# A change to a kernel

A Trainium2 kernel in Tile. Each change is traced through the code before it is run; then its result is given, and at the end why.

## The inputs

From the reference program:

~~~python
kernel_name = 'mk_adj_preln_d2_adj_512_bb5bd6'
~~~

The reference program's inputs, by name, type and shape:

~~~text
x: float32 [64, 256, 512]
adj: float32 [64, 256, 256]
L0_gnn_Wq_w: float32 [512, 512]
L0_gnn_Wq_b: float32 [512]
L0_gnn_Wk_w: float32 [512, 512]
L0_gnn_Wk_b: float32 [512]
L0_gnn_Wv_w: float32 [512, 512]
L0_gnn_Wv_b: float32 [512]
L1_gnn_W: float32 [512, 512]
L1_gnn_b: float32 [512]
~~~

## The kernel

This version passes the check below.

~~~python
from contextlib import ExitStack
import concourse.bass as bass
import concourse.tile as tile
from concourse import mybir
from concourse.bass import ts
from concourse.masks import make_identity
from concourse._compat import with_exitstack
F32 = mybir.dt.float32
AF = mybir.ActivationFunctionType
ALU = mybir.AluOpType
AX = mybir.AxisListType
@with_exitstack
def kernel_body(
    ctx: ExitStack,
    tc: tile.TileContext,
    x: bass.AP,
    adj: bass.AP,
    wq: bass.AP,
    bq: bass.AP,
    wk: bass.AP,
    bk: bass.AP,
    wv: bass.AP,
    bv: bass.AP,
    w1: bass.AP,
    b1: bass.AP,
    out: bass.AP,
):
    nc = tc.nc
    P = 128
    B, N, D = x.shape
    G = 2
    NP = B // G
    NB = N // P
    Q = 32
    NQ = P // Q
    TB = G * NB
    NT = G * N
    DC = D // P
    HD = D // 2
    EPS = 1e-5
    A11, A12, A22, S1, S2, S3, S4 = range(7)
    const = ctx.enter_context(tc.tile_pool(name="const", bufs=1))
    xp = ctx.enter_context(tc.tile_pool(name="xp", bufs=2))
    hp = ctx.enter_context(tc.tile_pool(name="hp", bufs=3))
    ap = ctx.enter_context(tc.tile_pool(name="ap", bufs=2))
    p1 = ctx.enter_context(tc.tile_pool(name="p1", bufs=1))
    p2 = ctx.enter_context(tc.tile_pool(name="p2", bufs=2))
    sm = ctx.enter_context(tc.tile_pool(name="sm", bufs=4))
    dr = ctx.enter_context(tc.tile_pool(name="dr", bufs=2, space=bass.MemoryType.DRAM))
    ps_m = ctx.enter_context(tc.tile_pool(name="ps_m", bufs=6, space=bass.MemoryType.PSUM))
    ps_k = ctx.enter_context(tc.tile_pool(name="ps_k", bufs=1, space=bass.MemoryType.PSUM))
    x_tiles, a_tiles, q_tiles = {}, {}, {}
    sub, add, mult = ALU.subtract, ALU.add, ALU.mult
    def of_graph(tile_, g):
        return tile_.rearrange("p (nb g) k -> p g nb k", g=G)[:, g]
    def in_dram(t, p, g):
        return t[G * p + g].rearrange("(nb p) k -> p nb k", p=P)
    def load_x(p):
        x_tiles[p] = xp.tile([P, TB, D], F32, tag="x", name=f"x_{p}")
        for g in range(G):
            nc.sync.dma_start(of_graph(x_tiles[p], g), in_dram(x, p, g))
    feats = {}
    def load_features(p):
        feats[p] = hp.tile([P, TB, D], F32, tag="h", name=f"h_a{p}")
        for g in range(G):
            nc.sync.dma_start(of_graph(feats[p], g), in_dram(x, p, g))
    def load_a(p):
        a_tiles[p] = ap.tile([P, TB, N], F32, tag="a", name=f"a_{p}")
        for g in range(G):
            nc.sync.dma_start(of_graph(a_tiles[p], g), in_dram(adj, p, g))
    def load_blocks(p):
        q_tiles[p] = p1.tile([P, NB, G * N // Q, Q], F32, tag="aq", name=f"aq_{p}")
        blocks = adj[G * p : G * p + G].rearrange(
            "g (j c) (kt i r) -> i c kt (g j) r", c=Q, i=NQ, r=Q
        )
        for i in range(NQ):
            nc.sync.dma_start(q_tiles[p][i * Q : (i + 1) * Q], blocks[i])
    wk_rows = p1.tile([P, DC, D], F32, tag="gT", name="wk_rows")
    wq_w1 = p1.tile([P, 7, 2, HD], F32, tag="yS", name="wq_w1")
    wq_rows = wq_w1[:, 0:DC].rearrange("p c h d -> p c (h d)")
    w1_21 = wq_w1[:, DC]
    wv_blocks = p2.tile([P, DC, D], F32, tag="hT", name="wv_blocks")
    w1_set = const.tile([P, 7, 2, HD], F32, tag="w1", name="w1_set")
    b_qk = const.tile([P, 2, DC], F32, tag="b_qk", name="b_qk")
    bqT, bkT = b_qk[:, 0], b_qk[:, 1]
    b1_all = const.tile([P, D], F32, tag="b1", name="b1_all")
    nc.gpsimd.dma_start(bqT, bq.rearrange("(c p) -> p c", p=P))
    nc.gpsimd.dma_start(bkT, bk.rearrange("(c p) -> p c", p=P))
    for first, count, half in ((0, 2, 0), (2, 2, 0), (0, 4, 1)):
        rows, cols = slice(first * P, (first + count) * P), ts(half, HD)
        for eng, tile_, w in ((nc.sync, wk_rows, wk), (nc.scalar, wq_rows, wq)):
            eng.dma_start(
                tile_[:, first : first + count, cols],
                w[rows, cols].rearrange("(c p) d -> p c d", p=P),
            )
    load_features(0)
    load_a(0)
    load_features(1)
    wv_view = wv.rearrange("(j c) (dc i r) -> i c dc j r", c=Q, i=NQ, r=Q)
    for i in range(NQ):
        nc.sync.dma_start(
            wv_blocks[i * Q : (i + 1) * Q].rearrange("p dc (j r) -> p dc j r", r=Q), wv_view[i]
        )
    load_a(1)
    def load_the_rest():
        load_features(2)
        w1_view = w1.rearrange("(j t p) (i f) -> i j p t f", p=P, t=2, f=HD)
        nc.sync.dma_start(w1_set[:, A11], w1_view[0, 0])
        nc.sync.dma_start(w1_set[:, A12], w1_view[0, 1])
        nc.sync.dma_start(w1_21, w1_view[1, 0])
        nc.sync.dma_start(w1_set[:, A22], w1_view[1, 1])
        load_blocks(0)
        load_x(0)
        spread_degrees(0)
        load_x(1)
        nc.sync.dma_start(b1_all, b1.partition_broadcast(P))
    ones_sq = const.tile([P, P], F32, tag="ones_sq", name="ones_sq")
    nc.vector.memset(ones_sq, 1.0)
    ident = const.tile([P, P], F32, tag="ident", name="ident")
    make_identity(nc, ident)
    minus_half = const.tile([P, TB], F32, tag="mhalf", name="minus_half")
    nc.gpsimd.memset(minus_half, -0.5)
    m_set = const.tile([P, 7, 2, HD], F32, tag="m", name="m_set")
    v_set = const.tile([P, 7, 2, HD], F32, tag="wv", name="v_set")
    gb = const.tile([P, DC], F32, tag="gb", name="gb")
    c_all = ps_k.tile([P, D], F32, tag="c", name="c_all")
    b1_row = ps_k.tile([P, D], F32, tag="b1_row", name="b1_row")
    s0 = const.tile([P, 1], F32, tag="s0", name="s0")
    def weight_steps(w, w21, eng=nc.vector):
        return [
            lambda: eng.tensor_tensor(w[:, S1], w21, w[:, A22], add),
            lambda: eng.tensor_tensor(w[:, S2], w[:, S1], w[:, A11], sub),
            lambda: eng.tensor_tensor(w[:, S3], w[:, A11], w21, sub),
            lambda: eng.tensor_tensor(w[:, S4], w[:, A12], w[:, S2], sub),
        ]
    def weight_sums(w, w21, eng=nc.vector):
        for step in weight_steps(w, w21, eng):
            step()
    def one_by_one(steps, last):
        for step in steps:
            with tc.issue_after(last):
                last = step().ins
        return last
    def half_of(w, w21, i, j):
        return w21 if (i, j) == (1, 0) else w[:, (A11, A12, None, A22)[2 * i + j]]
    def run_in():
        pm = ps_m.tile([P, P], F32, tag="pm", name="pm_run_in")
        for _ in range(10):
            in_order(pm, ones_sq, ones_sq, start=True, stop=True)
    def merge_query_key(behind_rows, behind_turns):
        m21 = p1.tile([P, 2, HD], F32, tag="A1", name="m21")
        for half, dcs in ((0, (0, 1)), (1, (0, 1)), (0, (2, 3)), (1, (2, 3))):
            pm = {
                dc: ps_m.tile([P, HD], F32, tag="pm", name=f"pm_mT_{dc}_{half}") for dc in dcs
            }
            for ocs in ((0, 1), (2, 3)):
                for dc in dcs:
                    for oc in ocs:
                        in_order(
                            pm[dc],
                            wq_rows[:, oc, ts(dc, P)],
                            wk_rows[:, oc, ts(half, HD)],
                            start=oc == 0,
                            stop=oc == DC - 1,
                        )
            for dc in dcs:
                to = half_of(m_set, m21, half, dc // 2)[:, dc % 2, :]
                if dc < 2 or half == 0:
                    with tc.issue_after(behind_rows):
                        behind_rows = nc.scalar.copy(to, pm[dc]).ins
                else:
                    with tc.issue_after(behind_turns):
                        behind_turns = nc.vector.tensor_copy(to, pm[dc]).ins
        return weight_steps(m_set, m21), behind_rows, behind_turns
    def weighted_rows(w, b, three, one):
        more = p1.tile([P, DC - 1, D], F32, tag=three, name=f"wr_{three}")
        acc = p1.tile([P, D], F32, tag=one, name=f"wr_{one}")
        parts_ = [acc] + [more[:, i] for i in range(DC - 1)]
        for oc in range(DC):
            last = nc.scalar.mul(parts_[oc], w[:, oc, :], b[:, oc : oc + 1])
        for oc in range(1, DC):
            added = nc.gpsimd.tensor_tensor(acc, acc, parts_[oc], add)
        return acc, last.ins, added.ins
    def bias_products():
        bb = const.tile([P, DC], F32, tag="bb", name="bb")
        nc.vector.tensor_tensor(bb, bqT, bkT, mult)
        bs = const.tile([P, 1], F32, tag="bs", name="bs")
        nc.vector.tensor_reduce(bs, bb, AX.X, add)
        return bs, *weighted_rows(wk_rows, bqT, "vS", "A0")
    def bias_terms(bs, g_rows):
        pc = ps_m.tile([P, DC + 1], F32, tag="pm", name="pc_gb")
        for dc in range(DC):
            in_order(
                pc[:, dc : dc + 1], g_rows[:, ts(dc, P)], ones_sq[:, 0:1], start=True, stop=True
            )
        in_order(pc[:, DC : DC + 1], ones_sq, bs, start=True, stop=True)
        nc.vector.tensor_copy(gb, pc[:, 0:DC])
        nc.vector.tensor_copy(s0, pc[:, DC : DC + 1])
    def query_row(c_rows):
        in_order(c_all, ones_sq, c_rows, start=True, stop=True)
    v21 = p1.tile([P, 2, HD], F32, tag="U3", name="v21")
    def value_weight_steps():
        return [
            lambda half=half, dc=dc: nc.vector.transpose(
                half_of(v_set, v21, half, dc // 2)[:, dc % 2, :], wv_blocks[:, dc, ts(half, HD)]
            )
            for half in range(2)
            for dc in range(DC)
        ]
    norms, deg, ds, terms, blocks, hTs, parts, second, sides = ({} for _ in range(9))
    flats, gTs, query_parts, weights, row_sums, turned, wTs, weight_parts, value_parts, aTs = (
        {} for _ in range(10)
    )
    measured, offsets = [], []
    last_product = [None]
    def in_order(*args, **kwargs):
        with tc.issue_after(last_product[0]) if last_product[0] else ExitStack():
            last_product[0] = nc.tensor.matmul(*args, **kwargs).ins
    def inverse_root(src, plus, name, tag="ir_r"):
        s = sm.tile([P, TB], F32, tag="ir_s", name=f"irs_{name}")
        nc.gpsimd.tensor_scalar(s, src, plus, None, add)
        r = sm.tile([P, TB], F32, tag=tag, name=f"irr_{name}")
        nc.gpsimd.tensor_tensor(r, s, minus_half, ALU.pow)
        return r
    def scale_offset(xt, name, order, scale=None):
        mv = sm.tile([P, TB, 2], F32, tag="mv", name=f"mv_{name}")
        for t in order:
            st = sm.tile([P, 6], F32, tag="st", name=f"st_{name}_{t}")
            nc.vector.bn_stats(st, xt[:, t, :])
            last = nc.vector.bn_aggr(mv[:, t, :], st)
        measured.append(last.ins)
        rd = inverse_root(mv[:, :, 1], EPS, name)
        if scale is not None:
            rs = sm.tile([P, TB], F32, tag="rs", name=f"rs_{name}")
            nc.gpsimd.tensor_tensor(rs, rd, scale, mult)
            rd = rs
        nm = sm.tile([P, TB], F32, tag="nm", name=f"nm_{name}")
        nc.gpsimd.tensor_scalar(nm, mv[:, :, 0], -1.0, None, mult)
        nb = sm.tile([P, TB], F32, tag="nb", name=f"nb_{name}")
        offsets.append(nc.gpsimd.tensor_tensor(nb, nm, rd, mult).ins)
        return rd, nb
    def normed(h, xt, rd, nb):
        for t in range(TB):
            nc.scalar.activation(
                h[:, t, :],
                xt[:, t, :],
                AF.Relu,
                bias=nb[:, t : t + 1],
                scale=rd[:, t : t + 1],
            )
    def measure(p):
        norms[p] = scale_offset(feats[p], f"a{p}", range(TB))
    def norm_features(p):
        normed(feats[p], feats[p], *norms[p])
    def measure_again(p):
        norms[p] = scale_offset(x_tiles[p], f"b{p}", (2, 3, 0, 1), deg[p][0])
    def claim(p):
        second[p] = hp.tile([P, TB, D], F32, tag="h", name=f"h_b{p}")
    def second_norm(p):
        normed(second[p], x_tiles[p], *norms[p])
    def degrees(p):
        sums = sm.tile([P, TB], F32, tag="deg", name=f"deg_{p}")
        measured.append(nc.vector.tensor_reduce(sums, a_tiles[p], AX.X, add).ins)
        d = inverse_root(sums, 1.0, f"d{p}", "d")
        flats[p] = dr.tile([NT], F32, tag="drow", name=f"dflat_{p}")
        nc.sync.dma_start(flats[p].rearrange("(t p) -> p t", p=P), d)
        deg[p] = d, None
    def spread_degrees(p):
        row = p1.tile([P, NT], F32, tag="drow", name=f"drow_{p}")
        nc.sync.dma_start(row, flats[p].partition_broadcast(P))
        deg[p] = deg[p][0], row
    def weigh_degrees(p):
        a, (d, row) = a_tiles[p], deg[p]
        s = sm.tile([P, TB], F32, tag="s", name=f"s_{p}")
        scratch = p1.tile([P, N], F32, tag="ad", name=f"ad_{p}")
        row_of = row.rearrange("p (nb g q) -> p g nb q", g=G, q=P)
        for t in range(TB):
            nc.vector.scalar_tensor_tensor(
                scratch.rearrange("p (nb q) -> p nb q", q=P),
                a[:, t, :].rearrange("p (nb q) -> p nb q", q=P),
                1.0,
                row_of[:, t % G],
                mult,
                mult,
                accum_out=s[:, t : t + 1],
            )
        nc.vector.tensor_tensor(s, s, d, add)
        ds[p] = sm.tile([P, TB], F32, tag="ds", name=f"ds_{p}")
        nc.vector.tensor_tensor(ds[p], s, d, mult)
    def add_graph_bias(p):
        xt = x_tiles[p]
        for t in range(TB):
            nc.vector.scalar_tensor_tensor(
                xt[:, t, :], b1_row, ds[p][:, t : t + 1], xt[:, t, :], mult, add
            )
    def find_terms(p):
        acc = sm.tile([P, TB], F32, tag="ka", name=f"ka_{p}")
        scratch = p1.tile([P, D], F32, tag="gS", name=f"hc_{p}")
        for t in range(TB):
            nc.vector.scalar_tensor_tensor(
                scratch, feats[p][:, t, :], 1.0, c_all, mult, mult, accum_out=acc[:, t : t + 1]
            )
        terms[p] = sm.tile([P, TB], F32, tag="ks", name=f"ks_{p}")
        nc.vector.tensor_scalar(terms[p], acc, s0[:, 0:1], None, add)
    def turn_blocks(p):
        blocks[p] = p1.tile([P, TB, D], F32, tag="hq", name=f"hq_{p}")
        for t in range(TB):
            nc.vector.transpose(blocks[p][:, t, :], feats[p][:, t, :])
    def transpose_features(p):
        hTs[p] = p2.tile([P, DC, NT], F32, tag="hT", name=f"hT_{p}")
        for t in range(TB):
            pt = ps_m.tile([P, DC, P], F32, tag="pm", name=f"pt_h_{p}_{t}")
            for dc in range(DC):
                with tc.issue_after(last_product[0]):
                    turn = nc.tensor.transpose(pt[:, dc, :], feats[p][:, t, ts(dc, P)], ident)
                    last_product[0] = turn.ins
            nc.scalar.copy(hTs[p][:, :, ts(t, P)], pt)
    def move(p, first, last, eng=None):
        if first == 0:
            hTs[p] = p2.tile([P, DC, NT], F32, tag="hT", name=f"hT_{p}")
        src = blocks[p].rearrange("p t (dc j c) -> p j dc t c", j=NQ, c=Q)
        dst = hTs[p].rearrange("p dc (t i c) -> p i dc t c", i=NQ, c=Q)
        for n in range(first, last):
            i, j = n // NQ, n % NQ
            copy = eng.tensor_copy if eng else nc.scalar.copy
            copy(dst[j * Q : (j + 1) * Q, i], src[i * Q : (i + 1) * Q, j])
    def left_sums(eng, parts_, s):
        a11, a12, a21, a22 = parts_
        s1, s2, s4 = (s[:, i] for i in range(3))
        eng.tensor_tensor(s1, a21, a22, add)
        eng.tensor_tensor(s2, s1, a11, sub)
        eng.tensor_tensor(a21, a11, a21, sub)
        last = eng.tensor_tensor(s4, a12, s2, sub)
        if eng is nc.gpsimd:
            read(last)
        return a11, a12, a22, s1, s2, a21, s4
    def right_steps(eng, parts_, t):
        b11, b12, b21, b22 = parts_
        t1, t2, t4 = (t[:, i] for i in range(3))
        return (b11, b21, b22, t1, t2, b12, t4), [
            lambda: eng.tensor_tensor(t1, b12, b11, sub),
            lambda: eng.tensor_tensor(t2, b22, t1, sub),
            lambda: eng.tensor_tensor(b12, b22, b12, sub),
            lambda: eng.tensor_tensor(t4, b21, t2, sub),
        ]
    def right_sums(eng, parts_, t):
        named, steps = right_steps(eng, parts_, t)
        for step in steps:
            last = step()
        if eng is nc.gpsimd:
            read(last)
        return named
    def halves(tile_):
        return [tile_[:, 2 * i : 2 * i + 2, ts(n, N)] for i in range(2) for n in range(2)]
    def feature_steps(p):
        hS = p1.tile([P, 3, 2, N], F32, tag="hS", name=f"hS_{p}")
        parts[p], steps = right_steps(nc.vector if p < 2 else nc.gpsimd, halves(hTs[p]), hS)
        return steps
    def find_feature_sums(p):
        for step in feature_steps(p):
            last = step()
        if p >= 2:
            read(last)
    def find_query_sums(p):
        gS = p1.tile([P, 3, 2, N], F32, tag="gS", name=f"gS_{p}")
        a11, a21, a12, a22 = halves(gTs[p])
        query_parts[p] = left_sums(nc.vector, (a11, a12, a21, a22), gS)
    def scale_weights(p, eng=None):
        rs = sm.tile([P, TB], F32, tag="rsum", name=f"rsum_{p}")
        nc.vector.reciprocal(rs, row_sums[p])
        for t in range(TB):
            row = weights[p][:, t // G, t % G]
            if eng:
                eng.tensor_scalar(row, row, rs[:, t : t + 1], None, mult)
            else:
                nc.scalar.mul(row, row, rs[:, t : t + 1])
    def turn_weights(p):
        turned[p] = p1.tile([P, NB, G, NB, P], F32, tag="gS", name=f"eq_{p}")
        for qb in range(NB):
            nc.vector.transpose(
                turned[p][:, qb].rearrange("p g kb k -> p (g kb k)"),
                weights[p][:, qb].rearrange("p g kb k -> p (g kb k)"),
            )
    def move_weights(p, first, last, eng=None):
        if first == 0:
            wTs[p] = p1.tile([P, NB, G, NB, P], F32, tag="wT", name=f"wT_{p}")
        src = turned[p].rearrange("p qb g kb (j c) -> p j (qb g kb) c", c=Q)
        dst = wTs[p].rearrange("p qb g kb (i c) -> p i (qb g kb) c", c=Q)
        for n in range(first, last):
            i, j = n // NQ, n % NQ
            copy = eng.tensor_copy if eng else nc.scalar.copy
            copy(dst[j * Q : (j + 1) * Q, i], src[i * Q : (i + 1) * Q, j])
    def find_weight_sums(p):
        wS = p1.tile([P, 3, G, P], F32, tag="wS", name=f"wS_{p}")
        quarters = [wTs[p][:, qb, :, kb, :] for qb in range(NB) for kb in range(NB)]
        weight_parts[p] = left_sums(nc.gpsimd, quarters, wS)
    def find_value_sums(p):
        b11, b21, b22, t1, t2, t3, t4 = value_parts[p]
        nc.gpsimd.tensor_tensor(t2, b22, t1, sub)
        read(nc.gpsimd.tensor_tensor(t4, b21, t2, sub))
    last_sums = []
    def turn_adjacency(p):
        if p < NP - 1:
            aTs[p] = p1.tile([P, NB, G, N], F32, tag="aT", name=f"aT_{p}")
        else:
            place = p2.tile([P, DC, NT], F32, tag="hT", name=f"aT_{p}")
            aTs[p] = place[:, 0:NB].rearrange("p nb (g q) -> p nb g q", g=G)
            last_sums.append(place[:, NB:DC].rearrange("p c (t g k) -> p (c t) g k", g=G, k=P))
        for kt in range(NB):
            nc.vector.transpose(
                aTs[p][:, kt].rearrange("p g q -> p (g q)"),
                q_tiles[p][:, kt].rearrange("p j r -> p (j r)"),
            )
        if p + 1 < NP:
            load_blocks(p + 1)
    def add_selves(p):
        aT = aTs[p]
        for kt in (1, 0):
            diag = aT[:, kt, :, ts(kt, P)]
            nc.gpsimd.tensor_tensor(
                diag, diag, ident.unsqueeze(1).broadcast_to([P, G, P]), add
            )
    def find_adjacency_sums(p, selves=True):
        aT = aTs[p]
        if selves:
            add_selves(p)
        if p < NP - 1:
            aS = p1.tile([P, 3, G, P], F32, tag="aS", name=f"aS_{p}")
        else:
            aS = last_sums[0]
        quarters = [aT[:, j, :, ts(i, P)] for j in range(2) for i in range(2)]
        sides[p] = right_sums(nc.gpsimd, quarters, aS)
    def find_node_sums(p):
        h = second[p]
        hbS = p1.tile([P, 3, G, HD], F32, tag="hbS", name=f"hbS_{p}")
        a11, a12, a21, a22 = (
            h[:, j * G : j * G + G, ts(i, HD)] for i in range(2) for j in range(2)
        )
        eng = nc.gpsimd if p < NP - 2 else nc.vector
        second[p] = left_sums(eng, (a11, a12, a21, a22), hbS)
    def add_value_bias(p):
        nc.gpsimd.dma_start(
            x_tiles[p],
            bv.partition_broadcast(P).unsqueeze(1).broadcast_to([P, TB, D]),
            accum_op=add,
        )
    v = const.tile([P, TB, D], F32, tag="v", name="v")
    last_read = {}
    def read(ins):
        last_read[ins.ins.engine] = ins.ins
        return ins
    def temp(tag, name):
        return p1.tile([P, 2, HD], F32, tag=tag, name=f"{tag}_{name}")
    def products(name, shape, left_of, right_of, inner):
        banks = {}
        def product(bank, left, right, start=False):
            if start:
                banks[bank] = ps_m.tile(shape, F32, tag="pm", name=f"pm_{name}_{bank}")
            for r in range(2):
                for k in range(inner):
                    in_order(
                        banks[bank][:, r],
                        left_of(left, r, k),
                        right_of(right, r, k),
                        start=start and r == 0 and k == 0,
                        stop=r == 1 and k == inner - 1,
                        skip_group_check=True,
                    )
            return banks[bank]
        return product
    def query_stage(p):
        b11, b21, b22, t1, t2, t3, t4 = parts[p]
        gT = p1.tile([P, DC, NT], F32, tag="gT", name=f"gT_{p}")
        gTs[p] = gT
        product = products(
            f"g_{p}",
            [P, 2, HD],
            lambda w, r, k: m_set[:, w, k, ts(r, P)],
            lambda part, r, k: part[:, k, :],
            2,
        )
        a, u2, u3 = (temp(tag, f"g{p}") for tag in ("A1", "U2", "U3"))
        pm = {}
        def bias(i, r):
            return gb[:, 2 * i + r : 2 * i + r + 1]
        def block(i, n):
            return gT[:, 2 * i : 2 * i + 2, ts(n, N)]
        def corner(i, n, bank, more):
            for r in range(2):
                read(
                    nc.vector.scalar_tensor_tensor(
                        block(i, n)[:, r, :], bank[:, r, :], bias(i, r), more[:, r, :], add, add
                    )
                )
        def p_1():
            pm["chain"] = product(0, A11, b11, True)
            read(nc.scalar.copy(a, pm["chain"]))
        def p_5():
            pm["rest"] = product(2, S1, t1, True)
        def p_6():
            product(0, S2, t2)
            read(nc.scalar.copy(u2, pm["chain"]))
        def p_2():
            corner(0, 0, product(1, A12, b21, True), a)
        def p_7():
            product(0, S3, t3)
            read(nc.scalar.copy(u3, pm["chain"]))
            corner(1, 1, pm["rest"], u3)
        def p_4():
            product(0, A22, t4)
            for r in range(2):
                read(
                    nc.scalar.activation(
                        block(1, 0)[:, r, :], pm["chain"][:, r, :], AF.Identity, bias=bias(1, r)
                    )
                )
        def p_3():
            product(2, S4, b22)
            corner(0, 1, pm["rest"], u2)
        return {1: p_1, 2: p_2, 3: p_3, 4: p_4, 5: p_5, 6: p_6, 7: p_7}
    def value_stage(p):
        b11, b21, b22, t1, t2, t3, t4 = parts[p]
        product = products(
            f"v_{p}",
            [P, 2, HD],
            lambda part, r, k: part[:, k, ts(r, P)],
            lambda w, r, k: v_set[:, w, k, :],
            2,
        )
        pm, t = {}, {}
        vS = p1.tile([P, 3, G, HD], F32, tag="vS", name=f"vS_{p}")
        def block(i, n):
            return v[:, 2 * n : 2 * n + 2, ts(i, HD)]
        value_parts[p] = (
            *(block(0, 0), block(0, 1), block(1, 1)), *(vS[:, 0], vS[:, 1], block(1, 0), vS[:, 2])
        )
        def p_1():
            pm["chain"] = product(0, b11, A11, True)
            t["a"] = temp("A0", f"v{p}")
            read(nc.scalar.copy(t["a"], pm["chain"]))
        def p_5():
            pm["rest"] = product(2, t1, S1, True)
        def p_6():
            product(0, t2, S2)
            t["u2"] = temp("U2", f"v{p}")
            read(nc.scalar.copy(t["u2"], pm["chain"]))
        def p_2():
            side = product(1, b21, A12, True)
            read(nc.vector.tensor_tensor(block(0, 0), side, t["a"], add))
        def p_7():
            product(0, t3, S3)
            u3 = temp("A1", f"v{p}")
            read(nc.scalar.copy(u3, pm["chain"]))
            read(nc.vector.tensor_tensor(block(1, 1), pm["rest"], u3, add))
        def p_4():
            product(0, t4, A22)
            read(nc.vector.tensor_tensor(vS[:, 0], pm["chain"], block(0, 0), sub))
            read(nc.vector.tensor_tensor(block(1, 0), block(1, 1), pm["chain"], sub))
        def p_3():
            product(2, b22, S4)
            read(nc.vector.tensor_tensor(block(0, 1), pm["rest"], t["u2"], add))
        return {1: p_1, 2: p_2, 3: p_3, 4: p_4, 5: p_5, 6: p_6, 7: p_7}
    def score_stage(p):
        a11, a12, a22, s1, s2, s3, s4 = query_parts[p]
        b11, b21, b22, t1, t2, t3, t4 = parts[p]
        e = p1.tile([P, NB, G, NB, P], F32, tag="e", name=f"e_{p}")
        sums = sm.tile([P, TB], F32, tag="esum", name=f"esum_{p}")
        weights[p], row_sums[p] = e, sums
        product = products(
            f"s_{p}",
            [P, G, P],
            lambda part, g, k: part[:, k, ts(g, P)],
            lambda part, g, k: part[:, k, ts(g, P)],
            2,
        )
        pm = {}
        def block(qb, kb):
            return e[:, qb, :, kb, :]
        first, u2, u3, c22 = block(0, 0), block(0, 1), block(1, 0), block(1, 1)
        def exponentials(qb, kb, scores):
            for g in range(G):
                t = qb * G + g
                read(
                    nc.scalar.activation(
                        block(qb, kb)[:, g], scores[:, g], AF.Exp, bias=terms[p][:, t : t + 1]
                    )
                )
        def mask(qb):
            for g in range(G):
                t = qb * G + g
                row = e[:, qb, g].rearrange("p kb k -> p (kb k)")
                read(
                    nc.vector.scalar_tensor_tensor(
                        row, row, 1.0, a_tiles[p][:, t, :], mult, mult, accum_out=sums[:, t : t + 1]
                    )
                )
        def p_1():
            pm[0] = product(0, a11, b11, True)
            read(nc.scalar.copy(first, pm[0]))
        def p_6():
            pm[1] = product(1, s2, t2, True)
            read(nc.vector.tensor_tensor(u2, pm[1], first, add))
        def p_5():
            pm[2] = product(2, s1, t1, True)
        def p_7():
            product(1, s3, t3)
            read(nc.vector.tensor_tensor(u3, pm[1], first, add))
            read(nc.vector.tensor_tensor(c22, pm[2], u3, add))
        def p_2():
            product(0, a12, b21)
            exponentials(0, 0, pm[0])
            exponentials(1, 1, c22)
        def p_4():
            pm[3] = product(3, a22, t4, True)
            read(nc.vector.tensor_tensor(u3, pm[3], u3, add))
            exponentials(1, 0, u3)
        def p_3():
            product(2, s4, b22)
            read(nc.vector.tensor_tensor(u2, pm[2], u2, add))
            exponentials(0, 1, u2)
            mask(1)
            mask(0)
        return {1: p_1, 2: p_2, 3: p_3, 4: p_4, 5: p_5, 6: p_6, 7: p_7}
    def output_stage(p):
        a11, a12, a22, s1, s2, s3, s4 = weight_parts[p]
        b11, b21, b22, t1, t2, t3, t4 = value_parts[p]
        xt = x_tiles[p]
        product = products(
            f"o_{p}",
            [P, G, HD],
            lambda part, g, k: part[:, g, :],
            lambda part, g, k: part[:, g, :],
            1,
        )
        pm = {}
        def block(n, i):
            return xt[:, n * G : n * G + G, ts(i, HD)]
        def into(n, i, bank):
            read(nc.vector.tensor_tensor(block(n, i), bank, block(n, i), add))
        def by_way_of(tag, n, i):
            more = temp(tag, f"o{p}")
            read(nc.scalar.copy(more, pm["chain"]))
            eng = nc.gpsimd if p < NP - 1 else nc.vector
            read(eng.tensor_tensor(block(n, i), block(n, i), more, add))
        def p_1():
            pm["chain"] = product(0, a11, b11, True)
            by_way_of("A0", 0, 0)
        def p_5():
            pm["rest"] = product(2, s1, t1, True)
            into(1, 1, pm["rest"])
        def p_6():
            product(0, s2, t2)
            by_way_of("A1", 0, 1)
        def p_2():
            into(0, 0, product(1, a12, b21, True))
        def p_7():
            product(0, s3, t3)
            by_way_of("U3" if p < NP - 1 else "U2", 1, 1)
        def p_4():
            product(0, a22, t4)
            into(1, 0, pm["chain"])
        def p_3():
            product(2, s4, b22)
            into(0, 1, pm["rest"])
        return {1: p_1, 2: p_2, 3: p_3, 4: p_4, 5: p_5, 6: p_6, 7: p_7}
    def neighbour_stages(p):
        xt, d = x_tiles[p], deg[p][0]
        a11, a12, a22, s1, s2, s3, s4 = second[p]
        c11, c21, c22, u1, u2, u3, u4 = sides[p]
        yS = p1.tile([P, 7, 2, N], F32, tag="yS", name=f"yS_{p}")
        b11, b21, b22, t1, t2, t3, t4 = (yS[:, i] for i in range(7))
        pm, t = {}, {}
        l_banks = {}
        def gather(bank, left, right, start=False):
            if start:
                l_banks[bank] = ps_m.tile([P, 2, G, P], F32, tag="pm", name=f"pm_l_{p}_{bank}")
            for fi in range(2):
                for g in range(G):
                    in_order(
                        l_banks[bank][:, fi, g, :],
                        left[:, g, ts(fi, P)],
                        right[:, g, :],
                        start=start and fi == 0 and g == 0,
                        stop=fi == 1 and g == 1,
                        skip_group_check=True,
                    )
            return l_banks[bank].rearrange("p f g i -> p f (g i)")
        product = products(
            f"w_{p}",
            [P, 2, HD],
            lambda part, r, k: part[:, k, ts(r, P)],
            lambda w, r, k: w1_set[:, w, k, :],
            2,
        )
        def block(i, n):
            return xt[:, n * G : n * G + G, ts(i, HD)]
        def factor(n, r):
            return d[:, n * G + r : n * G + r + 1]
        def into(i, n, bank):
            for r in range(G):
                to = block(i, n)[:, r, :]
                read(
                    nc.vector.scalar_tensor_tensor(
                        to, bank[:, r, :], factor(n, r), to, mult, add
                    )
                )
        def by_way_of(tag, i, n):
            more = temp(tag, f"w{p}")
            for r in range(G):
                read(nc.scalar.mul(more[:, r, :], pm["w"][:, r, :], factor(n, r)))
            read(nc.gpsimd.tensor_tensor(block(i, n), block(i, n), more, add))
        def l_1():
            pm["l"] = gather(0, a11, c11, True)
            read(nc.scalar.copy(b11, pm["l"]))
        def l_2():
            side = gather(1, a12, c21, True)
            read(nc.vector.tensor_tensor(b11, side, b11, add))
        def l_6():
            gather(0, s2, u2)
            t["part"] = temp("U3", f"l{p}")
            read(nc.vector.tensor_tensor(t["part"], pm["l"], b11, sub))
        def l_5():
            pm["rest"] = gather(2, s1, u1, True)
        def l_7():
            gather(0, s3, u3)
            three = temp("A0", f"l{p}")
            read(nc.scalar.copy(three, pm["l"]))
            read(nc.vector.tensor_tensor(b22, pm["rest"], three, add))
            read(nc.gpsimd.tensor_tensor(t2, b22, t["part"], sub))
        def l_4():
            gather(0, a22, u4)
            read(nc.scalar.copy(b21, pm["l"]))
        def l_3():
            gather(2, s4, c22)
            read(nc.vector.tensor_tensor(t2, t2, pm["rest"], sub))
            read(nc.vector.tensor_tensor(t1, pm["rest"], t["part"], add))
            read(nc.gpsimd.tensor_tensor(t3, t2, b11, sub))
            read(nc.gpsimd.tensor_tensor(t4, b21, t2, sub))
        def w_1():
            pm["w"] = product(0, b11, A11, True)
            by_way_of("A1", 0, 0)
        def w_2():
            into(0, 0, product(1, b21, A12, True))
        def w_6():
            product(0, t2, S2)
            by_way_of("U2", 0, 1)
        def w_5():
            pm["w_rest"] = product(2, t1, S1, True)
            into(1, 1, pm["w_rest"])
        def w_7():
            product(0, t3, S3)
            by_way_of("U3", 1, 1)
        def w_3():
            product(2, b22, S4)
            into(0, 1, pm["w_rest"])
        def w_4():
            product(0, t4, A22)
            into(1, 0, pm["w"])
        return (
            {1: l_1, 2: l_2, 3: l_3, 4: l_4, 5: l_5, 6: l_6, 7: l_7},
            {1: w_1, 2: w_2, 3: w_3, 4: w_4, 5: w_5, 6: w_6, 7: w_7},
        )
    def store(p):
        xt = x_tiles[p]
        if p < NP - 1:
            for g in range(G):
                nc.sync.dma_start(in_dram(out, p, g), of_graph(xt, g))
            return
        for i, n in ((0, 0), (1, 1), (0, 1), (1, 0)):
            for g in range(G):
                nc.sync.dma_start(
                    out[G * p + g, n * P : (n + 1) * P, ts(i, HD)], xt[:, n * G + g, ts(i, HD)]
                )
    def run(order, stages, work=None):
        begun = {}
        for token in order.split():
            letter, number = token[0], int(token[1])
            if letter not in begun:
                made = stages[letter]()
                if letter in "lwLW":
                    pair = "lw" if letter in "lw" else "LW"
                    begun[pair[0]], begun[pair[1]] = made
                else:
                    begun[letter] = made
            begun[letter][number]()
            todo = [c for c in (work or {}).get(token, ()) if c[1] < NP]
            if todo:
                with ExitStack() as behind:
                    for ins in last_read.values():
                        behind.enter_context(tc.issue_after(ins))
                    for call, p, *more in todo:
                        call(p, *more)
    def later(stage, p):
        return lambda: stage(p)
    def around(p):
        neighbours = later(neighbour_stages, p)
        return {
            "g": later(query_stage, p + 1),
            "o": later(output_stage, p),
            "v": later(value_stage, p + 1),
            "s": later(score_stage, p + 1),
            "l": neighbours,
            "w": neighbours,
        }
    def work_around(p):
        work = {
            "g1": [(move_weights, p, 8, 16)],
            "g6": [(find_weight_sums, p), (move, p + 2, 0, 4), (claim, p), (load_features, p + 3)],
            "g7": [(move, p + 2, 4, 6)],
            "o5": [(weigh_degrees, p + 1)],
            "o6": [(move, p + 2, 6, 10), (find_terms, p + 2)],
            "o7": [(move, p + 2, 10, 12), (degrees, p + 2), (add_value_bias, p + 1)],
            "v1": [(move, p + 2, 12, 16)],
            "o3": [(find_adjacency_sums, p), (measure_again, p)],
            "v5": [(find_query_sums, p + 1)],
            "v7": [(second_norm, p), (find_node_sums, p)],
            "v3": [(find_value_sums, p + 1)],
            "s3": [(spread_degrees, p + 2), (load_a, p + 3)],
            "l7": [(measure, p + 3)],
            "l4": [(scale_weights, p + 1)],
            "l3": [(find_feature_sums, p + 2)],
            "w2": [(turn_weights, p + 1)],
            "w6": [(norm_features, p + 3)],
            "w5": [(turn_adjacency, p + 1)],
            "w7": [(move_weights, p + 1, 0, 8)],
            "w3": [(turn_blocks, p + 3)],
            "w4": [(add_graph_bias, p), (store, p), (load_x, p + 2)],
        }
        if p == 0:
            work["g6"] = [(find_weight_sums, 0), (claim, 0), (load_features, 3)]
            work["g7"] = []
            work["o5"] = []
            work["o6"] = [(norm_features, 2), (find_terms, 1), (turn_blocks, 2)]
            work["o7"] = [
                (move, 2, 0, 2),
                (degrees, 2),
                (add_value_bias, 1),
            ]
            work["v1"] = [(move, 2, 2, 7)]
            work["v6"] = [(move, 2, 7, 11)]
            work["v7"] = [(move, 2, 11, 16)] + work["v7"]
            work["o3"] = [(add_selves, 0), (measure_again, 0), (find_adjacency_sums, 0, False)]
            work["l6"] = [(weigh_degrees, 1), (spread_degrees, 2), (load_a, 3)]
            work["s3"] = []
        if p == 1:
            work["g2"] = [(find_terms, 2)]
        return work
    run_in()
    bs, g_rows, last_act, last_pool = bias_products()
    with tc.issue_after(last_pool):
        measure(0)
    first_offsets = offsets[-1]
    with tc.issue_after(measured[-1]), tc.issue_after(first_offsets):
        degrees(0)
    with tc.issue_after(measured[-1]), tc.issue_after(last_pool):
        measure(1)
    last_dve = measured[-1]
    m_steps, last_act, last_dve = merge_query_key(last_act, last_dve)
    with tc.issue_after(last_act), tc.issue_after(first_offsets):
        c_rows, last_act, last_pool = weighted_rows(wq_rows, bkT, "hbS", "U2")
    load_the_rest()
    with tc.issue_after(last_act):
        norm_features(0)
        transpose_features(0)
    h_steps = feature_steps(0)
    last_dve = one_by_one(
        m_steps[:3] + h_steps[:3] + [m_steps[3], h_steps[3]]
        + value_weight_steps(),
        last_dve,
    )
    behind = ExitStack()
    behind.enter_context(tc.issue_after(last_dve))
    run(
        "g1 g5 g6 g2 g7 v1 g4 g3 v5 v6 s1 s6 s5 s7 s2 s4 s3 v7 v2 v4 v3",
        {
            "g": later(query_stage, 0),
            "v": later(value_stage, 0),
            "s": later(score_stage, 0),
        },
        {
            "g1": [(norm_features, 1)],
            "g6": [(lambda p: bias_terms(bs, g_rows), 0)],
            "g2": [(lambda p: query_row(c_rows), 0), (lambda p: weight_sums(v_set, v21), 0)],
            "g7": [(find_terms, 0)],
            "g3": [(find_query_sums, 0), (turn_blocks, 1), (degrees, 1)],
            "v5": [(move, 1, 0, 6, nc.gpsimd)],
            "v6": [(move, 1, 6, 8)],
            "s1": [(move, 1, 8, 12), (lambda p: weight_sums(w1_set, w1_21, nc.gpsimd), 0)],
            "s3": [(scale_weights, 0, nc.vector), (turn_weights, 0), (load_a, 2)],
            "v7": [(move, 1, 12, 16), (find_feature_sums, 1), (add_value_bias, 0)],
            "v2": [(move_weights, 0, 0, 8)],
            "v3": [
                (turn_adjacency, 0),
                (weigh_degrees, 0),
                (spread_degrees, 1),
                (measure, 2),
                (find_value_sums, 0),
                (lambda p: nc.scalar.copy(b1_row, b1_all), 0),
            ],
        },
    )
    behind.close()
    for p in range(NP - 2):
        run(
            "g1 g5 g6 g2 g7 o1 o5 g4 o6 g3 o2 o7 v1 o4 o3 v5 v6 v2 v7 s1 s6 v4 s5 v3 s7 "
            "l1 s2 l2 s4 l6 s3 l5 l7 w1 l4 l3 w2 w6 w5 w7 w3 w4",
            around(p),
            work_around(p),
        )
    p = NP - 2
    ends = later(neighbour_stages, NP - 1)
    run(
        "g1 g5 g6 g2 g7 o1 o5 g4 o6 g3 o2 o7 v1 o4 o3 v5 v6 s1 s6 s5 s7 s2 s4 s3 v7 v2 v4 v3 "
        "l1 l2 l6 l5 l7 O1 l4 O5 l3 O6 O2 O7 O3 O4 w1 w2 w6 w5 w7 w3 L1 w4 "
        "L2 L6 L5 L7 W1 L4 L3 W2 W6 W5 W7 W3 W4",
        {**around(p), "O": later(output_stage, NP - 1), "L": ends, "W": ends},
        {
            "g1": [(move_weights, p, 8, 16)],
            "g6": [(find_weight_sums, p)],
            "o5": [(weigh_degrees, p + 1), (turn_adjacency, p + 1)],
            "o7": [(add_value_bias, p + 1)],
            "o3": [(find_adjacency_sums, p), (find_query_sums, p + 1)],
            "s1": [(find_adjacency_sums, p + 1)],
            "s6": [(measure_again, p)],
            "s3": [(scale_weights, p + 1, nc.vector), (turn_weights, p + 1)],
            "v7": [
                (claim, p),
                (second_norm, p),
                (find_node_sums, p),
                (move_weights, p + 1, 0, 8, nc.gpsimd),
            ],
            "v3": [(move_weights, p + 1, 8, 12)],
            "l1": [
                (move_weights, p + 1, 12, 16),
                (find_weight_sums, p + 1),
                (find_value_sums, p + 1),
            ],
            "l3": [(add_graph_bias, p)],
            "O4": [(measure_again, p + 1)],
            "w6": [(claim, p + 1), (second_norm, p + 1), (find_node_sums, p + 1)],
            "w4": [(store, p)],
            "L7": [(add_graph_bias, p + 1)],
            "W4": [(store, p + 1)],
        },
    )
_INS = [
    "x",
    "adj",
    "L0_gnn_Wq_w",
    "L0_gnn_Wq_b",
    "L0_gnn_Wk_w",
    "L0_gnn_Wk_b",
    "L0_gnn_Wv_w",
    "L0_gnn_Wv_b",
    "L1_gnn_W",
    "L1_gnn_b",
]
_OUTS = [((64, 256, 512), "float32")]
def kernel(**inputs):
    import numpy as _np
    import concourse.bacc as _bacc
    import concourse.tile as _tile
    from concourse import mybir as _mybir
    from concourse.bass_utils import run_bass_kernel_spmd as _run
    nc = _bacc.Bacc("TRN2", target_bir_lowering=False, num_devices=1)
    arrays, args = {}, []
    for name in _INS:
        a = _np.ascontiguousarray(inputs[name])
        arrays[f"in_{name}_dram"] = a
        args.append(nc.dram_tensor(f"in_{name}_dram", a.shape, _mybir.dt.from_np(a.dtype), kind="ExternalInput").ap())
    for i, (shape, dtype) in enumerate(_OUTS):
        dt = _mybir.dt.from_np(_np.dtype(dtype))
        args.append(nc.dram_tensor(f"out_{i}_dram", shape, dt, kind="ExternalOutput").ap())
    with _tile.TileContext(nc) as tc:
        kernel_body(tc, *args)
    r = _run(nc, [arrays], core_ids=[0])
    got = tuple(r.results[0][f"out_{i}_dram"] for i in range(len(_OUTS)))
    return got[0]
~~~

## The check

Each version is built for the chip and then run in the instruction-level simulator with its race detector on. The run must end, and the outputs must be finite and agree with the reference within bounds. A version can fail by a data race, a semaphore race, a deadlock, NaN or inf, wrong values, a read of memory that it has not written, or a refusal by the build. The simulator fills memory that was never written with NaN and refuses most reads of bytes that still belong to an earlier tile. Tile gives a tile its slot at its first write; tiles of one tag take their slots in the order in which the code first writes them, while other ready work may be reordered; a deadlock over slots is found when the kernel is built. The race detector takes semaphore waits and drains, with what follows from them, as order. Queue order serves between TensorE's matmuls and transposes, except in the row-tile case below; on another engine it does not order a compute instruction's write after an earlier compute instruction's read, whatever the distance. It also counts as data races, when nothing orders them, two engines on one PSUM bank and 32-partition quadrant, reads included; two matmuls from different row tiles of one tiling mode into one bank and quadrant; and two Pool instructions in which different Q7 cores both read or both write the same 16 partitions, the cores being counted from each operand's start partition. A wait on an engine's compute instruction covers its earlier compute instructions. Most reads of SBUF or PSUM bytes last written under another tensor's name are refused, padding included.

## Change 1, to the kernel above

~~~diff
--- before.py
+++ after.py
@@ -101,14 +101,14 @@
         nc.sync.dma_start(
             wv_blocks[i * Q : (i + 1) * Q].rearrange("p dc (j r) -> p dc j r", r=Q), wv_view[i]
         )
-    load_a(1)
     def load_the_rest():
-        load_features(2)
         w1_view = w1.rearrange("(j t p) (i f) -> i j p t f", p=P, t=2, f=HD)
         nc.sync.dma_start(w1_set[:, A11], w1_view[0, 0])
         nc.sync.dma_start(w1_set[:, A12], w1_view[0, 1])
         nc.sync.dma_start(w1_21, w1_view[1, 0])
         nc.sync.dma_start(w1_set[:, A22], w1_view[1, 1])
+        load_a(1)
+        load_features(2)
         load_blocks(0)
         load_x(0)
         spread_degrees(0)
@@ -172,12 +172,13 @@
                     with tc.issue_after(behind_turns):
                         behind_turns = nc.vector.tensor_copy(to, pm[dc]).ins
         return weight_steps(m_set, m21), behind_rows, behind_turns
-    def weighted_rows(w, b, three, one):
+    def weighted_rows(w, b, three, one, behind=None):
         more = p1.tile([P, DC - 1, D], F32, tag=three, name=f"wr_{three}")
         acc = p1.tile([P, D], F32, tag=one, name=f"wr_{one}")
         parts_ = [acc] + [more[:, i] for i in range(DC - 1)]
         for oc in range(DC):
-            last = nc.scalar.mul(parts_[oc], w[:, oc, :], b[:, oc : oc + 1])
+            with tc.issue_after(behind) if behind else ExitStack():
+                last = nc.scalar.mul(parts_[oc], w[:, oc, :], b[:, oc : oc + 1])
         for oc in range(1, DC):
             added = nc.gpsimd.tensor_tensor(acc, acc, parts_[oc], add)
         return acc, last.ins, added.ins
@@ -430,6 +431,9 @@
             aS = last_sums[0]
         quarters = [aT[:, j, :, ts(i, P)] for j in range(2) for i in range(2)]
         sides[p] = right_sums(nc.gpsimd, quarters, aS)
+    def adjacency_sums_behind(p):
+        with tc.issue_after(offsets[-1]):
+            find_adjacency_sums(p, False)
     def find_node_sums(p):
         h = second[p]
         hbS = p1.tile([P, 3, G, HD], F32, tag="hbS", name=f"hbS_{p}")
@@ -839,7 +843,7 @@
             work["v1"] = [(move, 2, 2, 7)]
             work["v6"] = [(move, 2, 7, 11)]
             work["v7"] = [(move, 2, 11, 16)] + work["v7"]
-            work["o3"] = [(add_selves, 0), (measure_again, 0), (find_adjacency_sums, 0, False)]
+            work["o3"] = [(add_selves, 0), (measure_again, 0), (adjacency_sums_behind, 0)]
             work["l6"] = [(weigh_degrees, 1), (spread_degrees, 2), (load_a, 3)]
             work["s3"] = []
         if p == 1:
@@ -850,14 +854,13 @@
     with tc.issue_after(last_pool):
         measure(0)
     first_offsets = offsets[-1]
-    with tc.issue_after(measured[-1]), tc.issue_after(first_offsets):
+    with tc.issue_after(first_offsets):
+        c_rows, turned_rows, last_pool = weighted_rows(wq_rows, bkT, "hbS", "U2", last_act)
+    with tc.issue_after(measured[-1]), tc.issue_after(last_pool):
         degrees(0)
-    with tc.issue_after(measured[-1]), tc.issue_after(last_pool):
-        measure(1)
-    last_dve = measured[-1]
-    m_steps, last_act, last_dve = merge_query_key(last_act, last_dve)
-    with tc.issue_after(last_act), tc.issue_after(first_offsets):
-        c_rows, last_act, last_pool = weighted_rows(wq_rows, bkT, "hbS", "U2")
+        with tc.issue_after(measured[-1]):
+            measure(1)
+    m_steps, last_act, last_dve = merge_query_key(turned_rows, measured[-1])
     load_the_rest()
     with tc.issue_after(last_act):
         norm_features(0)
@@ -868,6 +871,9 @@
         + value_weight_steps(),
         last_dve,
     )
+    v_steps = weight_steps(v_set, v21)
+    with tc.issue_after(offsets[-1]):
+        weight_sums(w1_set, w1_21, nc.gpsimd)
     behind = ExitStack()
     behind.enter_context(tc.issue_after(last_dve))
     run(
@@ -880,12 +886,12 @@
         {
             "g1": [(norm_features, 1)],
             "g6": [(lambda p: bias_terms(bs, g_rows), 0)],
-            "g2": [(lambda p: query_row(c_rows), 0), (lambda p: weight_sums(v_set, v21), 0)],
+            "g2": [(lambda p: query_row(c_rows), 0), (degrees, 1), (lambda p: [s() for s in v_steps[:2]], 0)],
             "g7": [(find_terms, 0)],
-            "g3": [(find_query_sums, 0), (turn_blocks, 1), (degrees, 1)],
+            "g3": [(find_query_sums, 0), (turn_blocks, 1), (lambda p: [s() for s in v_steps[2:]], 0)],
             "v5": [(move, 1, 0, 6, nc.gpsimd)],
             "v6": [(move, 1, 6, 8)],
-            "s1": [(move, 1, 8, 12), (lambda p: weight_sums(w1_set, w1_21, nc.gpsimd), 0)],
+            "s1": [(move, 1, 8, 12)],
             "s3": [(scale_weights, 0, nc.vector), (turn_weights, 0), (load_a, 2)],
             "v7": [(move, 1, 12, 16), (find_feature_sums, 1), (add_value_bias, 0)],
             "v2": [(move_weights, 0, 0, 8)],
~~~

### Trace

1. Hunks, in order.
 - `load_a(1)` and `load_features(2)` move into `load_the_rest`, after the w1 loads (sync queue; tags "a" and "h").
 - `weighted_rows` gains `behind`, an issue edge for its ScalarE multiplies.
 - New `adjacency_sums_behind` wraps `find_adjacency_sums(p, False)` in `issue_after(offsets[-1])`; "o3" of p = 0 uses it.
 - The prologue now makes `c_rows` (tags "hbS", "U2") before `degrees(0)`, `measure(1)` and `merge_query_key`.
 - `v_steps = weight_steps(v_set, v21)` is built before the run, and the w1 sums move from "s1" to there.
 - `degrees(1)` moves from "g3" to "g2". The four value weight sums split: two at "g2", two at "g3" (tags "wv" and "U3").

2. Loads. Does `a_1` still take a legal slot, and is it loaded before use? Pool `ap` has two buffers; `load_a(0)` comes first and `load_a(1)` second, so both have slots. The first reader of `a_tiles[1]` is `degrees(1)` at "g2", traced after `load_the_rest()`. Tag "h" has three buffers, and h_a0, h_a1, h_a2 keep their order. `spread_degrees(0)` needs `flats[0]`, which `degrees(0)` sets, and that call still precedes `load_the_rest()`. This place closes.

3. The moved `c_rows`. Are its sources written? `wq_rows` is loaded on the scalar queue and `bkT` on gpsimd, both earlier in the code. Its multiplies follow `last_act`, the last multiply of `g_rows`, and its Pool adds follow `first_offsets`. "hbS" and "U2" have no earlier tile. `c_rows` is read by `query_row` at "g2", while the next U2 tile, u2 of `query_stage(0)`, is first written at "g6".
 Is that a cycle? The u2 copy needs `query_row`'s matmul to be done. In the matmul chain that one follows the g6 products and g2's `product(1, A12, b21, True)`, which uses another bank. None of these needs the u2 copy. The next write of bank 0 is g7's, after `query_row`. No cycle there.

4. `degrees(0)` and `measure(1)` under the new edges. `measured[-1]` is measure(0)'s `bn_aggr` on entry and the row-sum reduction for the inner block; `last_pool` is the last c_rows add. All are traced earlier, so the edges point backward. `merge_query_key(turned_rows, measured[-1])` takes a ScalarE and a VectorE instruction, as its two chains need.

5. w1 sums on Pool before the run. They read `w1_set` A11, A12, A22 and `w1_21`, all loaded in `load_the_rest()`. `w1_21` lies in the yS tile, which stays live until these reads; the next yS tile appears only in `neighbour_stages(0)`. Operands are in SBUF and equal in shape, which Pool accepts. Closed.

6. The split value sums. The list of steps is:
 - step 0: `w[:, S1] = w21 + w[:, A22]`, which reads v21;
 - step 1: S2 = S1 - A11;
 - step 2: `eng.tensor_tensor(w[:, S3], w[:, A11], w21, sub)`, which reads v21;
 - step 3: S4 = A12 - S2.
 Now `v_steps[:2]` sits at "g2" and `v_steps[2:]` at "g3". Are the results there in time? v5 needs S1, v6 needs S2, v7 needs S3, v3 needs S4; the run order begins "g1 g5 g6 g2 g7 v1 g4 g3 v5 v6", so every producer is traced before its consumer. Data order is sound.

7. Is the storage of v21 also sound? `v21 = p1.tile([P, 2, HD], F32, tag="U3", name="v21")`, and `p1` has `bufs=1`. It is first written in `value_weight_steps()`, before the run. The next tile of tag U3 is u3 of `query_stage(0)`: `a, u2, u3 = (temp(tag, f"g{p}") for tag in ("A1", "U2", "U3"))`. Its first write is in p_7, `read(nc.scalar.copy(u3, pm["chain"]))`, at "g7". That slot is freed only when every accessor of v21 is done, and step 2 is one of them. Step 2 is now traced at "g3", later than "g7".

8. Could step 2 be scheduled ahead of g7 and so free the slot? The work of a token is entered under `for ins in last_read.values(): behind.enter_context(tc.issue_after(ins))`. At "g3" the last VectorE entry is the second half of `corner(0, 1, pm["rest"], u2)`, traced by p_3 just before. Step 2 runs on VectorE, so it has an edge behind that corner.
 Follow what the corner needs:
 - it reads bank 2 after `product(2, S4, b22)` of g3;
 - by `in_order` that product follows g4's `product(0, A22, t4)`;
 - g4's product writes bank 0, whose earlier content the u3 copy of g7 must first have read;
 - so the corner comes after the u3 copy.
 The ring is: u3 copy waits for v21's release; the release waits for step 2; step 2 waits for `corner(0, 1)`; the corner waits for g3's matmuls; these wait for g4's matmuls; these wait for the u3 copy.

9. Is any link optional? In the base, all four sums hung on "g2", before "g7", so v21's last reader came ahead of u3. Now the reader is held by an explicit edge, the matmul chain is explicit, and the read-before-overwrite of bank 0 is a tracked dependency. U3 has a single slot. Nothing breaks the ring; no reordering of ready work helps, since none of its members becomes ready.

10. Remaining places. `adjacency_sums_behind` puts right_sums behind the last Pool offset instruction, made by `measure_again(0)` in the same "o3" list; it points backward. `degrees(1)` at "g2" needs only `a_1`, `minus_half` and a `dr` tile. Neither adds a fault.

11. Weighing. One fault, certain on every schedule: the single U3 slot is wanted by u3 at "g7" while v21's last read is pinned behind "g3", which itself needs u3's copy. It is met in scheduling, at the build, ahead of any run. The forecast is a deadlock over slots.

Verdict before the run: it deadlocks (chance of passing: 3 in 100).

### Result

The version deadlocked.

~~~text
DeadlockException: Deadlock detected!
Tile U3_g0_337 (needed by I-388, InstTensorCopy from kernel.py::511) is waiting for a slot of tag 'U3' of pool 'p1' (bufs=1); all of that tag's slots are held by v21_126.
Tile a_2_516 (needed by I-517, InstDMACopy from kernel.py::70) is waiting for a slot of tag 'a' of pool 'ap' (bufs=2); all of that tag's slots are held by a_0_101, a_1_264.
Tile aq_1_565 (needed by I-566, InstDMACopy from kernel.py::77) is waiting for a slot of tag 'aq' of pool 'p1' (bufs=1); all of that tag's slots are held by aq_0_270.
Tile h_a3_639 (needed by I-640, InstDMACopy from kernel.py::66) is waiting for a slot of tag 'h' of pool 'hp' (bufs=3); all of that tag's slots are held by h_a0_98, h_a1_104, h_a2_267.
Tile x_2_1059 (needed by I-1060, InstDMACopy from kernel.py::61) is waiting for a slot of tag 'x' of pool 'xp' (bufs=2); all of that tag's slots are held by x_0_275, x_1_280.
Tile drow_1_579 (needed by I-580, InstDMACopy from kernel.py::271) is waiting for a slot of tag 'drow' of pool 'p1' (bufs=1); all of that tag's slots are held by drow_0_278.
If the tiles on a line above must be live at the same time, raise bufs= for their tag or give some of them another tag.
  line 980, in kernel: with _tile.TileContext(nc) as tc:
~~~

## Trying a fix

Steps 7 and 8 found it: `U3_g0_337`, wanted by the copy I-388, waits for `v21_126`. The repair puts `v_steps[2]`, the last reader of `v21`, back at "g2". The S4 step reads no `v21` and can stay at "g3", so the split survives.

~~~diff
--- before.py
+++ after.py
@@ -887,7 +887,7 @@
             "g1": [(norm_features, 1)],
             "g6": [(lambda p: bias_terms(bs, g_rows), 0)],
-            "g2": [(lambda p: query_row(c_rows), 0), (degrees, 1), (lambda p: [s() for s in v_steps[:2]], 0)],
+            "g2": [(lambda p: query_row(c_rows), 0), (degrees, 1), (lambda p: [s() for s in v_steps[:3]], 0)],
             "g7": [(find_terms, 0)],
-            "g3": [(find_query_sums, 0), (turn_blocks, 1), (lambda p: [s() for s in v_steps[2:]], 0)],
+            "g3": [(find_query_sums, 0), (turn_blocks, 1), (lambda p: [s() for s in v_steps[3:]], 0)],
             "v5": [(move, 1, 0, 6, nc.gpsimd)],
             "v6": [(move, 1, 6, 8)],
~~~

Both readers of `v21` now hang behind the corner of "g2", which needs no copy of "g7", so the U3 slot can be freed before `u3` is written. S4 at "g3" touches only `v_set` and still precedes v3. No tile or byte is added. The other waiting tiles look like consequences of the ring; the remaining risk is a second fault among the moved loads and issue edges. Chance of passing: 92 in 100.

The patched version passed the check.

The run confirms that the ring is gone and that the other waits hung on it; the patched version was not run on a chip. The patch cures the fault. It gives up the later place of the S3 sum: three sums stand at "g2", one at "g3". Another place to mend is the tag of v21: "aS", say, has its next tile at "o3". No run tested the moved loads and edges alone.

## Why change 1 failed

A one-slot tag gives its slot to the next tile only after the last access of the tile before: the sharing comes from the code and the message, the release is how Tile works. Before the change all four sums stood at "g2", ahead of "g7", so every read of v21 could finish before the next U3 tile was first written.

On a chip. The build stops while the instructions are being ordered, so no program exists and nothing reaches a chip.

The trace in hindsight. The forecast was right. Steps 7 and 8 decided it. Two small false steps, neither of which bears on the verdict. Step 1 says that `load_features(2)` moves into `load_the_rest`; it stood there already and only moves behind the w1 loads and `load_a(1)`. Step 10 says `degrees(1)` "needs only `a_1`, `minus_half` and a `dr` tile"; it also takes `sm` tiles of tags "deg", "ir_s" and "d". With `bufs=4` they fit: up to and including that call the code makes 2 "deg", 4 "ir_s" and 2 "d" tiles. The patched version, which moves only the S3 sum back, passed, so the verdicts of steps 2 to 5 and 10, that those places add no fault, hold in the check.

To carry over. When a read or write of a tile is moved later, find the tile that needs its slot (with a one-slot tag, the next tile of that tag) and check whether that tile's first write now comes before the moved access in the code. If it does, follow every order between the two for a ring, such as data dependencies, `issue_after` edges, overwrites of PSUM banks, waits for other slots and the order in which tiles of one tag are first written.
